# Attention operand stack packed to 51 rows, with its row of ones set by GpSimd at start-up

A Trainium2 kernel in raw Bass, reviewed for correctness before it was run.

## The reference

~~~python
import numpy as np
import jax
import jax.numpy as jnp
def _softmax(x, axis=-1):
    return jax.nn.softmax(x, axis=axis)
def _gelu(x):
    return jax.nn.gelu(x, approximate=True)
def _silu(x):
    return jax.nn.silu(x)
def _sigmoid(x):
    return jax.nn.sigmoid(x)
def _layernorm(x, axis=-1, eps=1e-05):
    m = jnp.mean(x, axis=axis, keepdims=True)
    v = jnp.var(x, axis=axis, keepdims=True)
    return (x - m) / jnp.sqrt(v + eps)
def _scatter_add(tgt, idx, src, axis=0):
    return tgt.at[idx].add(src)
def _segment_sum(src, seg, n):
    return jax.ops.segment_sum(src, seg, n)
kernel_name = 'mk_seq_postln_d1_jaxref_r8_7b682f'
def setup_inputs(seed: int=0):
    np.random.seed(seed)
    _w = jnp.asarray
    def _L0_attn_setup():
        import jax, jax.numpy as jnp
        import numpy as np
        D_MODEL = 128
        NUM_HEADS = 16
        D_K = D_MODEL // NUM_HEADS
        ROPE_THETA = 10000.0
        def _apply_rope(t):
            S, dk = (t.shape[-2], t.shape[-1])
            inv_freq = 1.0 / ROPE_THETA ** (jnp.arange(0, dk, 2) / dk)
            angles = jnp.outer(jnp.arange(S), inv_freq)
            cos = jnp.repeat(jnp.cos(angles), 2, axis=-1).astype(t.dtype)
            sin = jnp.repeat(jnp.sin(angles), 2, axis=-1).astype(t.dtype)
            t_even = t[..., 0::2]
            t_odd = t[..., 1::2]
            t_rot = jnp.stack([-t_odd, t_even], axis=-1).reshape(t.shape)
            return t * cos + t_rot * sin
        key = jax.random.key(seed)
        kx, kq, kk, kv, ko = jax.random.split(key, 5)
        B, S = (4, 256)
        std = (2.0 / (D_MODEL + D_MODEL)) ** 0.5
        def w(k):
            return jax.random.truncated_normal(k, -3.0, 3.0, (D_MODEL, D_MODEL), jnp.float32) * std
        return {'x': jax.random.normal(kx, (B, S, D_MODEL), jnp.float32), 'Wq': w(kq), 'Wk': w(kk), 'Wv': w(kv), 'Wo': w(ko)}
    _L0_attn_in = _L0_attn_setup()
    def _L0_ffn_setup():
        import jax, jax.numpy as jnp
        import numpy as np
        D, H, E, K, S = (128, 256, 8, 2, 1)
        B, L = (4, 256)
        key = jax.random.key(seed)
        ks = jax.random.split(key, 9)
        std = 0.02
        return {'x': jax.random.normal(ks[0], (B, L, D), dtype=jnp.float32), 'router_w': jax.random.normal(ks[1], (E, D), dtype=jnp.float32) * std, 'experts_bias': jnp.zeros((E,), dtype=jnp.float32), 'w1': jax.random.normal(ks[2], (E, D, H), dtype=jnp.float32) * std, 'w3': jax.random.normal(ks[3], (E, D, H), dtype=jnp.float32) * std, 'w2': jax.random.normal(ks[4], (E, H, D), dtype=jnp.float32) * std, 'sw1': jax.random.normal(ks[5], (S, D, H), dtype=jnp.float32) * std, 'sw3': jax.random.normal(ks[6], (S, D, H), dtype=jnp.float32) * std, 'sw2': jax.random.normal(ks[7], (S, H, D), dtype=jnp.float32) * std}
    _L0_ffn_in = _L0_ffn_setup()
    _d = {'L0_attn_x': _L0_attn_in['x'], 'L0_attn_Wq': _L0_attn_in['Wq'], 'L0_attn_Wk': _L0_attn_in['Wk'], 'L0_attn_Wv': _L0_attn_in['Wv'], 'L0_attn_Wo': _L0_attn_in['Wo'], 'L0_ffn_router_w': _L0_ffn_in['router_w'], 'L0_ffn_experts_bias': _L0_ffn_in['experts_bias'], 'L0_ffn_w1': _L0_ffn_in['w1'], 'L0_ffn_w3': _L0_ffn_in['w3'], 'L0_ffn_w2': _L0_ffn_in['w2'], 'L0_ffn_sw1': _L0_ffn_in['sw1'], 'L0_ffn_sw3': _L0_ffn_in['sw3'], 'L0_ffn_sw2': _L0_ffn_in['sw2']}
    _x0 = _d['L0_attn_x']
    _d['L0_attn_x'] = jax.random.normal(jax.random.fold_in(jax.random.key(seed), 1), (8, 512, 128), dtype=_x0.dtype)
    del _x0
    return _d
def reference(L0_attn_x, L0_attn_Wq, L0_attn_Wk, L0_attn_Wv, L0_attn_Wo, L0_ffn_router_w, L0_ffn_experts_bias, L0_ffn_w1, L0_ffn_w3, L0_ffn_w2, L0_ffn_sw1, L0_ffn_sw3, L0_ffn_sw2):
    def _L0_attn_ref(x, Wq, Wk, Wv, Wo):
        import jax, jax.numpy as jnp
        import numpy as np
        D_MODEL = 128
        NUM_HEADS = 16
        D_K = D_MODEL // NUM_HEADS
        ROPE_THETA = 10000.0
        def _apply_rope(t):
            S, dk = (t.shape[-2], t.shape[-1])
            inv_freq = 1.0 / ROPE_THETA ** (jnp.arange(0, dk, 2) / dk)
            angles = jnp.outer(jnp.arange(S), inv_freq)
            cos = jnp.repeat(jnp.cos(angles), 2, axis=-1).astype(t.dtype)
            sin = jnp.repeat(jnp.sin(angles), 2, axis=-1).astype(t.dtype)
            t_even = t[..., 0::2]
            t_odd = t[..., 1::2]
            t_rot = jnp.stack([-t_odd, t_even], axis=-1).reshape(t.shape)
            return t * cos + t_rot * sin
        B, S, D = x.shape
        H, dk = (NUM_HEADS, D_K)
        q = jnp.einsum('bsi,io->bso', x, Wq).reshape(B, S, H, dk).swapaxes(1, 2)
        k = jnp.einsum('bsi,io->bso', x, Wk).reshape(B, S, H, dk).swapaxes(1, 2)
        v = jnp.einsum('bsi,io->bso', x, Wv).reshape(B, S, H, dk).swapaxes(1, 2)
        q = _apply_rope(q)
        k = _apply_rope(k)
        scores = jnp.einsum('bhqd,bhkd->bhqk', q, k) / dk ** 0.5
        causal = jnp.tril(jnp.ones((S, S), dtype=bool))
        scores = jnp.where(causal, scores, -jnp.inf)
        attn = jax.nn.softmax(scores, axis=-1)
        out = jnp.einsum('bhqk,bhkd->bhqd', attn, v)
        out = out.swapaxes(1, 2).reshape(B, S, D)
        return jnp.einsum('bsi,io->bso', out, Wo)
    def _L0_ffn_ref(x, router_w, experts_bias, w1, w3, w2, sw1, sw3, sw2):
        import jax, jax.numpy as jnp
        import numpy as np
        D, H, E, K, S = (128, 256, 8, 2, 1)
        B, L = (4, 256)
        b, l, d = x.shape
        xf = x.reshape(-1, d)
        sg = jnp.einsum('td,sdh->tsh', xf, sw1)
        su = jnp.einsum('td,sdh->tsh', xf, sw3)
        shared_out = jnp.einsum('tsh,shd->td', jax.nn.silu(sg) * su, sw2)
        logits = xf @ router_w.T + experts_bias
        rw, sel = jax.lax.top_k(logits, K)
        rw = jax.nn.softmax(rw.astype(jnp.float32), axis=-1).astype(x.dtype)
        cw = (jax.nn.one_hot(sel, E, dtype=x.dtype) * rw[..., None]).sum(axis=1)
        g = jnp.einsum('td,edh->teh', xf, w1)
        u = jnp.einsum('td,edh->teh', xf, w3)
        eo = jax.nn.silu(g) * u
        moe_out = jnp.einsum('te,teh,ehd->td', cw, eo, w2)
        return (moe_out + shared_out).reshape(b, l, d)
    x = L0_attn_x
    x = _layernorm(x + _L0_attn_ref(x, L0_attn_Wq, L0_attn_Wk, L0_attn_Wv, L0_attn_Wo), axis=-1)
    x = _layernorm(x + _L0_ffn_ref(x, L0_ffn_router_w, L0_ffn_experts_bias, L0_ffn_w1, L0_ffn_w3, L0_ffn_w2, L0_ffn_sw1, L0_ffn_sw3, L0_ffn_sw2), axis=-1)
    return x
_drawn_inputs = setup_inputs
def setup_inputs(seed=0):
    import zlib
    import numpy as np
    out = dict(_drawn_inputs(seed))
    spreads = {'L0_ffn_experts_bias': (0.0, 0.8)}
    factors = {'L0_ffn_router_w': 8.0,
     'L0_ffn_w1': 8.0,
     'L0_ffn_w3': 8.0,
     'L0_ffn_w2': 8.0,
     'L0_ffn_sw1': 6.965,
     'L0_ffn_sw3': 6.879,
     'L0_ffn_sw2': 6.885}
    for name, (base, spread) in spreads.items():
        noise = np.random.default_rng([zlib.crc32(name.encode()), seed]).standard_normal(out[name].shape)
        drawn = base * np.exp(spread * noise) if base else spread * noise
        out[name] = jnp.asarray(drawn.astype(out[name].dtype))
    for name, factor in factors.items():
        out[name] = (out[name] * factor).astype(out[name].dtype)
    return out
~~~

## The kernel before

This version passed the check below.

Parts that the change does not touch are left out, as marked.

~~~python
from contextlib import ExitStack
import concourse.bass as bass
from concourse import mybir
ALU = mybir.AluOpType
ACT = mybir.ActivationFunctionType
F32 = mybir.dt.float32
BF16 = mybir.dt.bfloat16
F32R = mybir.dt.float32r
U32 = mybir.dt.uint32
AX_X = mybir.AxisListType.X
P = 128
NEG = -3.0e38
EPS = 1e-5
SLOTS = [(0, 0), (0, 1), (1, 0), (1, 1), (0, 2), (2, 0)]
VALUES_AT, V_AT = 2.51, 3.53
PREVIOUS = [(3.03, "heads_T", 0), (4.64, "norm", 0), (5.05, "heads_T", 1), (5.57, "norm", 1), (7.66, "out_T", 0),
            (8.42, "out", 0), (7.97, "ln1_stats", 0), (8.57, "ln1", 0), (9.32, "x1_T", 0),
            (9.16, "x1_split", 0), (11.45, "router", 0), (12.18, "weights", 0)]
NEXT = [(5.04, "x_T", 0), (6.01, "project", 0), (6.95, "project", 1), (8.45, "rope", 0), (10.6, "rest", 0),
        (11.92, "low", 0)]
MAX_AT = [(24.28, 36.36, 37.18), (7.0, 16.32, 16.98)]
UP_AT = (9.66, 22.15, 35.12, 47.0)
LAST_DOWN = 1.98
LAGS = (0.05, 0.05, 0.05, 1.16, 0.96)
def build_block(nc, x, wq, wk, wv, wo, cos, sin, ident, mask, iota, router, bias,
                w1, w3, w2, sw1, sw3, sw2, out):
    B, S, D = x.shape
    E, _, HID = w1.shape
    H = 16
    DK = D // H
    T = S // P
    SCALE = float(DK) ** -0.5
    HALVES = HID // P
    NE = E + 1
    CH = NE * HALVES
    KS = DK * len(SLOTS)
    KZ = 96
    KM = KZ + 3
    PER_PV = 4
    HH = H // 2
    MAX_UNITS = []
    for half in range(2):
        for i in range(T):
            stride = {0: 128, 1: 256, 2: 512, 3: 512}[i]
            n = S // stride
            MAX_UNITS += [(i, half * HH + h, n, stride) for h in range(0, HH, n)]
    NA = len(MAX_UNITS)
    NAH = NA // 2
    PAIRS = H // 2
    PAIR_UNITS = [[(0, 1, 0), (0, 3, 3 * P)], [(0, 0, 0)], [(1, 1, 0), (1, 3, 3 * P)], [(1, 0, 0)],
                  [(0, 2, 0), (1, 2, 2 * P)]]
    NU = len(PAIR_UNITS)
    NB = NU * PAIRS
    GROUPS = H // PER_PV
    UPG = NB // GROUPS
    PRING = 2 * UPG
    def first(s):
        return isinstance(s, int) and s == 0
    def last_one(s):
        return isinstance(s, int) and s == B - 1
    MU = T + 4 + NA
    assert MU % 2 == 0 and NAH % 2 == 0 and T % 2 == 0
    def project_use(s, n):
        return n if first(s) else PASS0 + MU * (s - 1) + T + n
    def max_use(s, u):
        if u < NAH:
            return 4 + u if first(s) else PASS0 + MU * (s - 1) + T + 4 + NAH + u
        return PASS0 + MU * s + T + (0 if last_one(s) else 4) + u - NAH
    def heads_use(s, t):
        return (PASS0 + MU * s + T + NAH if last_one(s) else PASS0 + MU * (s + 1)) + t
    PASS0 = 4 + NAH - T
    def steps(b):
        here = lambda lag: not isinstance(b, int) or 0 <= b - lag < B
        events = []
        def add(at, kind, n, lag):
            events.append((at, len(events), kind, n, lag))
        for v in range(NB):
            add(v, "scores", v, 0)
        for g in range(GROUPS - 1):
            add(VALUES_AT + UPG * (g + 1), "values", g, 0)
        add(VALUES_AT, "values", GROUPS - 1, 1)
        for at, kind, n in PREVIOUS:
            add(at, kind, n, 1)
        add(V_AT, "v", 0, 0)
        for at, kind, n in NEXT:
            add(at, kind, n, -1)
        for half, (begin, end, rows) in enumerate(MAX_AT):
            for k in range(NAH):
                add(begin + (end - begin) * k / (NAH - 1), "max", NAH * half + k, half - 1 if half == 0 else 0)
            add(rows, "max_rows", half, half - 1 if half == 0 else 0)
        for c in range(CH):
            k = min(int(c / (CH - 1) * (len(UP_AT) - 1)), len(UP_AT) - 2)
            at = UP_AT[k] + (UP_AT[k + 1] - UP_AT[k]) * (c / (CH - 1) * (len(UP_AT) - 1) - k)
            e = c // HALVES
            experts = [(0, "gate", c), (LAGS[0], "tanh", c), (LAGS[1], "up", c), (LAGS[2], "glu", c)]
            if c % HALVES == HALVES - 1:
                experts += [(LAGS[3], "down", e), (LAGS[4], "scale", e)]
            if c == CH - 1:
                experts += [(LAGS[4] + 0.5, "ln2_stats", 0), (LAGS[4] + 1.0, "ln2", 0)]
            for behind, kind, n in experts:
                lag = 1 + int((at + behind) // NB)
                alone = LAST_DOWN if last_one(b - lag) and kind in ("down", "scale") and c < CH - 1 else 0
                add((at + behind) % NB + alone, kind, n, lag)
        return [(kind, n, lag) for _, _, kind, n, lag in sorted(events) if here(lag)]
    with ExitStack() as ctx:
        def sb(name, shape, dt=F32):
            return ctx.enter_context(nc.sbuf_tensor(name, shape, dt))
        def sem(name):
            return ctx.enter_context(nc.semaphore(name))
        wq_sb = sb("wq_sb", [P, D]); wk_sb = sb("wk_sb", [P, D]); wv_sb = sb("wv_sb", [P, D])
        wo_sb = sb("wo_sb", [P, D])
        wqr_sb = sb("wqr_sb", [P, D]); wkr_sb = sb("wkr_sb", [P, D])
        cos_sb = sb("cos_sb", [P, S]); sin_sb = sb("sin_sb", [P, S])
        ident_sb = sb("ident_sb", [P, P]); mask_f = sb("mask_f", [P, P])
        ident_bf = sb("ident_bf", [P, P], BF16); mask_bf = sb("mask_bf", [P, P], BF16)
        iota_sb = sb("iota_sb", [P, E]); bias_sb = sb("bias_sb", [P, E]); router_sb = sb("router_sb", [P, E])
        w1_hi = sb("w1_hi", [P, NE, HID], F32R); w1_lo = sb("w1_lo", [P, NE, HID], F32R)
        w3_hi = sb("w3_hi", [P, NE, HID], F32R); w3_lo = sb("w3_lo", [P, NE, HID], F32R)
        w2_sb = sb("w2_sb", [P, NE, HALVES, D])
        minus_half = sb("minus_half", [P, T])
        x_t = sb("x_t", [P, T, D]); x_r = sb("x_r", [P, T, D]); xT = sb("xT", [P, S])
        qk = sb("qk", [P, 2, S]); rest = sb("rest", [P, 2, S])
        parts = sb("parts", [P, 3, 2, S], BF16)
        stack = sb("stack", [KM, 2, H, S], BF16)
        va = sb("va", [P, T, H, 32])
        negmax = sb("negmax", [P, H, T]); mrest = sb("mrest", [HH * T, P])
        mparts = sb("mparts", [HH * T, 3, P], BF16)
        probs = sb("probs", [P, PRING, S])
        ot = sb("ot", [P, GROUPS, S]); rden = sb("rden", [P, T, H]); on = sb("on", [P, T, D])
        onT = sb("onT", [P, S])
        r1 = sb("r1", [P, T, D]); stats = sb("stats", [P, T, 6]); mv = sb("mv", [P, T, 2])
        veps = sb("veps", [P, T]); rstd = sb("rstd", [P, T])
        x1 = sb("x1", [P, T, D]); x1T = sb("x1T", [P, S])
        x1T_hi = sb("x1T_hi", [P, S], F32R); x1T_lo = sb("x1T_lo", [P, S], F32R)
        logits = sb("logits", [P, T, E]); top = sb("top", [P, T, 8]); topi = sb("topi", [P, T, 8], U32)
        topf = sb("topf", [P, T, 2]); gap = sb("gap", [P, T]); egap = sb("egap", [P, T])
        den2 = sb("den2", [P, T]); rw = sb("rw", [P, T, 2])
        eq0 = sb("eq0", [P, T, E]); eq1 = sb("eq1", [P, T, E]); cw = sb("cw", [P, T, NE])
        th = sb("th", [P, 2, S]); gate = sb("gate", [P, 2, S]); hid = sb("hid", [P, 4, S])
        scaled = sb("scaled", [P, 2, T, D]); acc = sb("acc", [P, T, D])
        stats2 = sb("stats2", [P, T, 6]); mv2 = sb("mv2", [P, T, 2])
        veps2 = sb("veps2", [P, T]); rstd2 = sb("rstd2", [P, T])
        y_sb = sb("y_sb", [P, T, D])
        scratch = nc.dram_tensor("parts_scratch", [3, 2, P, S], BF16).ap()
        ps = ctx.enter_context(nc.psum_tensor("ps", [P, 8, S], F32))
        SC, M, PV, G, Y = 0, 2, 4, 5, 7
        ident_in = sem("ident_in"); qk_in = sem("qk_in"); first_in = sem("first_in"); w_in = sem("w_in"); x_in = sem("x_in"); setup_v = sem("setup_v"); setup_p = sem("setup_p")
        xT_ps = sem("xT_ps"); xT_sb = sem("xT_sb"); v_ps = sem("v_ps")
        part0 = sem("part0"); part1 = sem("part1"); part2 = sem("part2")
        rest_done = sem("rest_done"); va_sb = sem("va_sb")
        scr_out = sem("scr_out"); stacked = [sem("stacked_first_half"), sem("stacked_second_half")]
        m_filled = sem("m_filled"); m_used = sem("m_used"); maxT_ps = sem("maxT_ps"); max_split = sem("max_split")
        max_in = sem("max_in")
        st_ps = sem("st_ps"); exp_done = sem("exp_done"); masked = sem("masked"); pv_ps = sem("pv_ps")
        ot_sb = sem("ot_sb"); onT_ps = sem("onT_ps")
        onT_sb = sem("onT_sb"); wo_ps = sem("wo_ps"); r1_done = sem("r1_done"); xr_in = sem("xr_in"); qk_sb = sem("qk_sb")
        var1 = sem("var1"); rstd1_done = sem("rstd1_done"); x1_sb = sem("x1_sb"); x1T_ps = sem("x1T_ps")
        x1T_sb = sem("x1T_sb"); logit_ps = sem("logit_ps"); gap_done = sem("gap_done"); egap_done = sem("egap_done")
        w_hi = sem("w_hi"); w_lo = sem("w_lo"); x1T_high = sem("x1T_high"); x1T_low = sem("x1T_low")
        g_ps = sem("g_ps"); u_ps = sem("u_ps"); th_done = sem("th_done"); gate_done = sem("gate_done"); hid_done = sem("hid_done")
        y_ps = sem("y_ps"); scaled_done = sem("scaled_done"); acc_done = sem("acc_done")
        var2 = sem("var2"); rstd2_done = sem("rstd2_done"); y_sb_done = sem("y_sb_done"); out_done = sem("out_done")
        max_chain = sem("max_chain"); rden_done = sem("rden_done"); ln1_chain = sem("ln1_chain")
        route_chain = sem("route_chain"); ln2_chain = sem("ln2_chain"); logits_sb = sem("logits_sb")
        passed = sem("passed")
        def room(tile, n):
            return tile.rearrange("p a s -> p (a s)")[:, 0:n * HID].rearrange("p (e h) -> p e h", h=HID)
        def some(w, e0, e1):
            return w[e0:e1].rearrange("e d h -> d e h")
        half_e = E // 2
        staged = [(room(hid[:, :, :], E), w1_hi[:, 0:E, :], w1_lo[:, 0:E, :], some(w1, 0, E)),
                  (room(th[:, :, :], half_e), w3_hi[:, 0:half_e, :], w3_lo[:, 0:half_e, :], some(w3, 0, half_e)),
                  (room(gate[:, :, :], half_e), w3_hi[:, half_e:E, :], w3_lo[:, half_e:E, :], some(w3, half_e, E)),
                  (room(acc[:, :, :], 1), w1_hi[:, E:NE, :], w1_lo[:, E:NE, :], some(sw1, 0, 1)),
                  (room(x1[:, :, :], 1), w3_hi[:, E:NE, :], w3_lo[:, E:NE, :], some(sw3, 0, 1))]
        block = ctx.enter_context(nc.Block())
        STACK = 16 * 2 * len(SLOTS)
        FIRST_LOADS, W_LOADS = 6, 10
        def carry(eng):
            eng.sem_inc(passed, 1)
        def two_banks(f):
            return last_one(f)
        def gate_bank(f, c):
            return SC if two_banks(f) and c % 2 == 1 else G
        def later_passes(eng, run):
            run(1)
            with eng.Fori(2, B - 1) as b:
                run(b)
            run(B - 1)
            run(B)
            run(B + 1)
        @block.sync
        def _(sp):
            def load_x(b):
                if not first(b):
                    sp.wait_ge(xT_ps, b)
                    carry(sp)
                sp.dma_start(x_t[:, :, :], x[b].rearrange("(t p) d -> p t d", p=P)).then_inc(x_in, 16)
            def load_residual(b):
                if not first(b):
                    sp.wait_ge(r1_done, b)
                    carry(sp)
                sp.dma_start(x_r[:, :, :], x[b].rearrange("(t p) d -> p t d", p=P)).then_inc(xr_in, 16)
            def store_parts(s):
                sp.wait_ge(part2, s + 1)
                carry(sp)
                sp.wait_ge(part1, s + 1)
                carry(sp)
                if not first(s):
                    sp.wait_ge(stacked[0], s * STACK)
                    carry(sp)
                    sp.wait_ge(stacked[1], s * STACK)
                    carry(sp)
                sp.dma_start(scratch.rearrange("a c p n -> p a c n"), parts[:, :, :, :]).then_inc(scr_out, 16)
            def stack_parts(s, half):
                sp.wait_ge(scr_out, s * 16 + 16)
                carry(sp)
                if not first(s):
                    sp.wait_ge(st_ps, (s - 1) * NB + (half + 1) * NB // 2)
                    carry(sp)
                for k, both in enumerate(SLOTS):
                    for c, part in enumerate(both):
                        sp.dma_start(stack[DK * k:DK * k + DK, c, half * HH:(half + 1) * HH, :],
                                     scratch[part, c].rearrange("(d h) n -> d h n", h=H)[:, half * HH:(half + 1) * HH, :])\
                          .then_inc(stacked[half], 16)
            def stack_maxima(s, half):
                sp.wait_ge(max_split, 2 * s + half + 1)
                carry(sp)
                for a in range(3):
                    sp.dma_start(stack[KZ + a:KZ + a + 1, 0, half * HH:(half + 1) * HH, :]
                                 .rearrange("o h (t q) -> o (h t) q", q=P), mparts[:, a, :]).then_inc(max_in, 16)
            sp.dma_start(ident_sb[:, :], ident).then_inc(ident_in, 16)
            load_x(0)
            for dst, src in ((wq_sb, wq), (wk_sb, wk)):
                sp.dma_start(dst[:, :], src).then_inc(qk_in, 16)
            for dst, src in ((cos_sb, cos), (sin_sb, sin), (mask_f, mask),
                             (wv_sb, wv), (wo_sb, wo), (router_sb, router)):
                sp.dma_start(dst[:, :], src).then_inc(first_in, 16)
            store_parts(0)
            sp.wait_ge(setup_v, 7)
            stack_parts(0, 0)
            stack_parts(0, 1)
            sp.dma_start(iota_sb[:, :], iota).then_inc(w_in, 16)
            sp.dma_start(bias_sb[:, :], bias.rearrange("(o e) -> o e", o=1).broadcast_to([P, E])).then_inc(w_in, 16)
            for room, _, _, src in staged:
                sp.dma_start(room, src).then_inc(w_in, 16)
            for c in range(HALVES):
                sp.dma_start(w2_sb[:, 0:E, c, :], w2[:, c * P:(c + 1) * P, :].rearrange("e p d -> p e d")).then_inc(w_in, 16)
            sp.dma_start(w2_sb[:, E, :, :], sw2[0].rearrange("(c p) d -> p c d", p=P)).then_inc(w_in, 16)
            stack_maxima(0, 0)
            def run(b):
                following, current, previous, oldest = [not isinstance(b, int) or 0 <= b - lag < B for lag in (-1, 0, 1, 2)]
                if following:
                    load_x(b + 1)
                if previous:
                    load_residual(b - 1)
                if current and not first(b):
                    stack_parts(b, 1)
                if following:
                    store_parts(b + 1)
                if oldest:
                    sp.wait_ge(y_sb_done, (b - 2) * T + T)
                    carry(sp)
                    sp.dma_start(out[b - 2].rearrange("(t p) d -> p t d", p=P), y_sb[:, :, :]).then_inc(out_done, 16)
                if current:
                    stack_maxima(b, 1)
                if following:
                    stack_parts(b + 1, 0)
                    stack_maxima(b + 1, 0)
            run(0)
            later_passes(sp, run)
            sp.wait_ge(out_done, 16 * (B + 1))
            carry(sp)
        @block.gpsimd
        def _(pool):
            pool.memset(minus_half[:, :], -0.5).then_inc(setup_p, 1)
            pool.memset(va[:, :, :, :], 0.0).then_inc(setup_p, 1)
            pool.wait_ge(setup_p, 2)
            pool.memset(va[:, :, :, DK:DK + 1], 1.0).then_inc(setup_p, 1)
            pool.wait_ge(setup_p, 3)
            pool.memset(rstd[:, 0:1], 0.0).then_inc(scaled_done, 1)
            pool.memset(rstd[:, 1:2], 0.0).then_inc(out_done, 16)
            pool.memset(rstd[:, 2:3], 0.0).then_inc(acc_done, 1)
            pool.memset(rstd[:, 3:4], 0.0).then_inc(hid_done, 1)
            pool.memset(rstd2[:, 0:1], 0.0).then_inc(gate_done, 1)
            def mask_unit(b, v):
                pool.wait_ge(exp_done, b * NB + v + 1)
                carry(pool)
                blocks = PAIR_UNITS[v % NU]
                if len(blocks) == 2:
                    step = blocks[1][2]
                    area = probs[:, v % PRING, 0:step + P]
                    area = bass.AP(area.tensor, area.offset, [list(area.ap[0]), [step, 2], [1, P]])
                    pattern = [[0, 2], [1, P]]
                else:
                    area, pattern = probs[:, v % PRING, 0:P], [[1, P]]
                pool.affine_select(out=area, in_=area, compare_op=ALU.is_ge, fill=0.0, base=0,
                                   pattern=pattern, channel_multiplier=-1).then_inc(masked, 1)
            def add_expert(f, e):
                pool.wait_ge(scaled_done, f * NE + e + 2)
                pool.wait_ge(acc_done, f * NE + e + 1)
                pool.tensor_tensor(acc[:, :, :], x1[:, :, :] if e == 0 else acc[:, :, :],
                                   scaled[:, e % 2, :, :], ALU.add).then_inc(acc_done, 1)
            def rope_sum(s):
                pool.wait_ge(m_used, project_use(s, 3) + 1)
                pool.tensor_tensor(qk[:, :, :], qk[:, :, :], rest[:, :, :], ALU.add).then_inc(qk_sb, 1)
            def split_rest(s):
                pool.wait_ge(part0, s + 1)
                pool.tensor_tensor(rest[:, :, :], qk[:, :, :], parts[:, 0, :, :], ALU.subtract).then_inc(rest_done, 1)
            def split_low(s):
                pool.wait_ge(part1, s + 1)
                pool.tensor_tensor(parts[:, 2, :, :], rest[:, :, :], parts[:, 1, :, :], ALU.subtract).then_inc(part2, 1)
            def run(b):
                for kind, n, lag in steps(b):
                    s = b - lag
                    if kind == "scores":
                        mask_unit(s, n)
                    elif kind == "rope":
                        rope_sum(s)
                    elif kind == "rest":
                        split_rest(s)
                    elif kind == "low":
                        split_low(s)
                    elif kind == "scale":
                        add_expert(s, n)
# ... lines 326 to 341 left out
        def _(act):
# ... lines 343 to 349 left out
            def copy_xT(b):
                act.wait_ge(xT_ps, b + 1)
                if not first(b):
                    act.wait_ge(v_ps, b)
                act.activation(xT[:, :], ps[:, PV, :], ACT.Copy).then_inc(xT_sb, 1)
            def split_high(b):
                if not first(b):
# ... lines 357 to 362 left out
            def store_v(b):
                if not first(b):
                    act.wait_ge(pv_ps, b * GROUPS)
                act.wait_ge(v_ps, b + 1)
                act.activation(va[:, :, :, 0:DK], ps[:, PV, :].rearrange("p (t h d) -> p t h d", t=T, h=H),
                               ACT.Copy).then_inc(va_sb, 1)
# ... lines 369 to 404 left out
        def _(pe):
            def x_transposes(s):
# ... lines 407 to 409 left out
                for t in range(T):
                    last = pe.transpose(ps[:, PV, t * P:(t + 1) * P], x_t[:, t, :], ident_sb[:, :])
                last.then_inc(xT_ps, 1)
            def project(s, c):
                if c == 0:
                    pe.wait_ge(xT_sb, s + 1)
                for n, w in enumerate(((wq_sb, wqr_sb), (wk_sb, wkr_sb))[c]):
                    use = project_use(s, 2 * c + n)
# ... lines 418 to 420 left out
            def project_v(s):
# ... lines 422 to 425 left out
                for t in range(T):
                    last = pe.matmul(ps[:, PV, t * P:(t + 1) * P], xT[:, t * P:(t + 1) * P], wv_sb[:, :],
                                     start=True, stop=True)
                last.then_inc(v_ps, 1)
            def max_unit(s, u):
                i, h0, n, stride = MAX_UNITS[u]
# ... lines 432 to 435 left out
                for k in range(n):
                    at = k * stride
                    w = (i + 1) * P
                    pe.matmul(unit[:, at:at + w], stack[0:KZ, 0, h0 + k, i * P:(i + 1) * P],
                              stack[0:KZ, 1, h0 + k, 0:w], start=True, stop=False)
                    last = pe.matmul(unit[:, at + w - P:at + w], ident_bf[:, :], mask_bf[:, :],
                                     start=False, stop=True)
# ... lines 443 to 452 left out
            def scores_unit(s, v):
# ... lines 454 to 458 left out
                for k, j, at in PAIR_UNITS[v % NU]:
                    h = 2 * (v // NU) + k
                    last = pe.matmul(unit[:, at:at + S - j * P], stack[0:KM, 1, h, j * P:(j + 1) * P],
                                     stack[0:KM, 0, h, j * P:S], start=True, stop=True)
                last.then_inc(st_ps, 1)
            def weighted_values(s, g):
                pe.wait_ge(masked, s * NB + UPG * (g + 1))
                if g == 0:
# ... lines 467 to 469 left out
                    else:
                        pe.wait_ge(xT_sb, 2)
                elif g == 1:
                    pe.wait_ge(max_split, 2 * s + 2)
# ... lines 474 to 493 left out
            def out_transposes(s):
# ... lines 495 to 498 left out
                else:
                    pe.wait_ge(xT_sb, s + 3)
                for t in range(T):
                    pe.wait_ge(m_used, heads_use(s, t) + 1)
# ... lines 503 to 543 left out
                if e == 0:
                    pe.wait_ge(logits_sb, f + 1)
                else:
                    pe.wait_ge(scaled_done, f * NE + e + 1)
                for t in range(T):
                    for half in range(HALVES):
                        c = e * HALVES + half
                        last = pe.matmul(ps[:, Y, t * P:(t + 1) * P], hid[:, c % 4, t * P:(t + 1) * P],
                                         w2_sb[:, e, half, :], start=(half == 0), stop=(half == HALVES - 1))
                last.then_inc(y_ps, 1)
            def run(b):
                for kind, n, lag in steps(b):
                    s = b - lag
                    if kind == "max":
                        max_unit(s, n)
                    elif kind == "max_rows":
                        max_rows(s, n)
                    elif kind == "scores":
                        scores_unit(s, n)
                    elif kind == "values":
                        weighted_values(s, n)
                    elif kind == "x_T":
                        x_transposes(s)
                    elif kind == "project":
                        project(s, n)
                    elif kind == "v":
                        project_v(s)
                    elif kind == "heads_T":
                        heads_transposes(s, n)
                    elif kind == "out_T":
                        out_transposes(s)
                    elif kind == "out":
                        project_out(s)
                    elif kind == "x1_T":
                        x1_transposes(s)
                    elif kind == "router":
                        route(s)
                    elif kind == "gate":
                        up_gate(s, n)
                    elif kind == "up":
                        up(s, n)
                    elif kind == "down":
                        down(s, n)
            pe.wait_ge(ident_in, 16)
            x_transposes(0)
            pe.wait_ge(qk_in, 32)
            pe.wait_ge(setup_v, 4)
            project(0, 0)
            project(0, 1)
            pe.wait_ge(setup_v, 9)
            pe.wait_ge(setup_p, 3)
            pe.wait_ge(first_in, 16 * FIRST_LOADS)
            for u in range(NAH):
                max_unit(0, u)
            max_rows(0, 0)
            run(0)
            pe.wait_ge(w_in, 16 * W_LOADS)
            later_passes(pe, run)
        @block.vector
        def _(dve):
            dve.wait_ge(qk_in, 32)
            for src, dst in ((wq_sb, wqr_sb), (wk_sb, wkr_sb)):
                s4 = src[:, :].rearrange("p (a e h) -> p a e h", e=2, h=H)
                d4 = dst[:, :].rearrange("p (a e h) -> p a e h", e=2, h=H)
                dve.tensor_scalar(d4[:, :, 0, :], s4[:, :, 1, :], -1.0, None, ALU.mult).then_inc(setup_v, 1)
                dve.tensor_copy(d4[:, :, 1, :], s4[:, :, 0, :]).then_inc(setup_v, 1)
            def link(ins, semaphore, value):
                ins.then_inc(semaphore, 1)
                dve.wait_ge(semaphore, value)
            def rope_products(s, c):
                if not first(s):
                    dve.wait_ge(part2, s)
                for n, (dst, table) in enumerate(((qk, cos_sb), (rest, sin_sb))):
                    dve.wait_ge(m_filled, project_use(s, 2 * c + n) + 1)
                    dve.tensor_tensor(dst[:, c, :], ps[:, M + n, :], table[:, :], ALU.mult).then_inc(m_used, 1)
            def max_unit(s, u):
                i, h0, n, stride = MAX_UNITS[u]
                dve.wait_ge(m_filled, max_use(s, u) + 1)
                unit = ps[:, M + u % 2, :].rearrange("p (h s) -> p h s", s=stride)
                dve.tensor_reduce(negmax[:, h0:h0 + n, i], unit[:, :, 0:(i + 1) * P], AX_X, ALU.max,
                                  negate=True).then_inc(m_used, 1)
            def split_max(s, half):
                k = 2 * s + half
                dve.wait_ge(maxT_ps, k + 1)
                mT = ps[0:HH * T, PV, 0:P]
                link(dve.tensor_copy(mparts[:, 0, :], mT), max_chain, 3 * k + 1)
                link(dve.tensor_tensor(mrest[:, :], mT, mparts[:, 0, :], ALU.subtract), max_chain, 3 * k + 2)
                link(dve.tensor_copy(mparts[:, 1, :], mrest[:, :]), max_chain, 3 * k + 3)
                dve.tensor_tensor(mparts[:, 2, :], mrest[:, :], mparts[:, 1, :], ALU.subtract).then_inc(max_split, 1)
            def values_out(s, g):
                dve.wait_ge(pv_ps, s * GROUPS + g + 1)
                dve.tensor_copy(ot[:, g, :], ps[:, PV, :]).then_inc(ot_sb, 1)
            def normalize(s, pair):
                tiles = (2 * pair, 2 * pair + 1)
                for t in tiles:
                    dve.wait_ge(m_filled, heads_use(s, t) + 1)
                    oq = ps[:, M + t % 2, :].rearrange("p (h c) -> p h c", c=32)
                    ins = dve.reciprocal(rden[:, t, :], oq[:, :, DK])
                link(ins, rden_done, 2 * s + pair + 1)
# ... lines 643 to 708 left out
            ROUTE = 9
# ... lines 710 to 721 left out
            def scale_expert(f, e):
                dve.wait_ge(y_ps, f * NE + e + 1)
                if e >= 2:
                    dve.wait_ge(acc_done, f * NE + e)
                dve.tensor_tensor(scaled[:, e % 2, :, :], ps[:, Y, :].rearrange("p (t d) -> p t d", t=T),
                                  cw[:, :, e:e + 1].broadcast_to([P, T, D]), ALU.mult).then_inc(scaled_done, 1)
            def layernorm2_stats(f):
                dve.wait_ge(acc_done, f * NE + NE + 1)
                layernorm_stats(f, acc, stats2, mv2, veps2, ln2_chain, var2)
            def layernorm2_end(f):
                dve.wait_ge(out_done, f * 16 + 16)
                layernorm_end(f, acc, mv2, rstd2, rstd2_done, y_sb, y_sb_done)
            def run(b):
                for kind, n, lag in steps(b):
                    s = b - lag
                    if kind == "max":
                        max_unit(s, n)
                    elif kind == "max_rows":
                        split_max(s, n)
                    elif kind == "values":
                        values_out(s, n)
                    elif kind == "project":
                        rope_products(s, n)
                    elif kind == "norm":
                        normalize(s, n)
                    elif kind == "ln1_stats":
                        layernorm1_stats(s)
                    elif kind == "ln1":
                        layernorm1_end(s)
                    elif kind == "router":
                        route(s)
                    elif kind == "weights":
                        route_weights(s)
                    elif kind == "x1_split":
                        split_x1T(s)
                    elif kind == "glu":
                        gated(s, n)
                    elif kind == "scale":
                        scale_expert(s, n)
                    elif kind == "ln2_stats":
                        layernorm2_stats(s)
                    elif kind == "ln2":
                        layernorm2_end(s)
            dve.wait_ge(first_in, 16 * FIRST_LOADS)
            rope_products(0, 0)
            rope_products(0, 1)
            dve.wait_ge(ident_in, 16)
            dve.tensor_copy(ident_bf[:, :], ident_sb[:, :]).then_inc(setup_v, 1)
            dve.tensor_copy(mask_bf[:, :], mask_f[:, :]).then_inc(setup_v, 1)
            dve.memset(stack[32:64, :, :, :], 0.0).then_inc(setup_v, 1)
            dve.memset(stack[64:KZ, :, :, :], 0.0).then_inc(setup_v, 1)
            dve.memset(stack[KZ:KM, 1, :, :], 1.0).then_inc(setup_v, 1)
            for u in range(NAH):
                max_unit(0, u)
            split_max(0, 0)
            run(0)
            dve.wait_ge(w_in, 16 * W_LOADS)
            for w, high, _, _ in staged:
                dve.tensor_copy(high, w).then_inc(w_hi, 1)
            later_passes(dve, run)
_INS = ["x", "wq", "wk", "wv", "wo", "cos", "sin", "ident", "mask", "iota", "router", "bias",
        "w1", "w3", "w2", "sw1", "sw3", "sw2"]
def kernel(L0_attn_x, L0_attn_Wq, L0_attn_Wk, L0_attn_Wv, L0_attn_Wo, L0_ffn_router_w, L0_ffn_experts_bias,
           L0_ffn_w1, L0_ffn_w3, L0_ffn_w2, L0_ffn_sw1, L0_ffn_sw3, L0_ffn_sw2):
    import numpy as np
    import concourse.bacc as bacc
    from concourse.bass_utils import run_bass_kernel_spmd
    B, S, D = L0_attn_x.shape
    H, E = 16, L0_ffn_w1.shape[0]
    dk = D // H
    inv_freq = (1.0 / 10000.0 ** (np.arange(0, dk, 2, dtype=np.float32) / np.float32(dk))).astype(np.float32)
    angles = np.outer(np.arange(S, dtype=np.float32), inv_freq).astype(np.float32)
    table = lambda f: np.repeat(np.repeat(f(angles).astype(np.float32), 2, axis=1).T, H, axis=0)
    by_dim = lambda w: np.asarray(w).reshape(D, H, dk).transpose(0, 2, 1).reshape(D, D)
    arrays = {
        "x": L0_attn_x, "wq": by_dim(L0_attn_Wq), "wk": by_dim(L0_attn_Wk), "wv": L0_attn_Wv, "wo": L0_attn_Wo,
        "cos": table(np.cos), "sin": table(np.sin), "ident": np.eye(P, dtype=np.float32),
        "mask": np.triu(np.full((P, P), NEG, np.float32), 1),
        "iota": np.tile(np.arange(E, dtype=np.float32), (P, 1)),
        "router": np.asarray(L0_ffn_router_w).T, "bias": L0_ffn_experts_bias,
        "w1": L0_ffn_w1, "w3": L0_ffn_w3, "w2": L0_ffn_w2, "sw1": L0_ffn_sw1, "sw3": L0_ffn_sw3, "sw2": L0_ffn_sw2,
    }
    arrays = {f"in_{k}": np.ascontiguousarray(v) for k, v in arrays.items()}
    nc = bacc.Bacc("TRN2", target_bir_lowering=False, num_devices=1)
    args = [nc.dram_tensor(f"in_{k}", arrays[f"in_{k}"].shape, mybir.dt.from_np(arrays[f"in_{k}"].dtype),
                           kind="ExternalInput").ap() for k in _INS]
    out = nc.dram_tensor("out", (B, S, D), F32, kind="ExternalOutput").ap()
    build_block(nc, *args, out)
    r = run_bass_kernel_spmd(nc, [arrays], core_ids=[0])
    return r.results[0]["out"]
~~~

## The change

The stacked bf16 operand for the scores holds 48 rows of split query and key parts. The version before padded them with zeros to row 96, so that the three rows of ones could be written at an allowed start partition. The change drops the padding and puts the maxima and ones at rows 48 to 50. GpSimd fills partitions 32 to 63 of the key side with bf16 ones, two per fp32 word, before the part DMAs overwrite rows 32 to 47. This removes three DVE memsets from the start-up path and shortens the contraction from 99 rows to 51.

~~~diff
--- before.py
+++ after.py
@@ -1,5 +1,6 @@
 from contextlib import ExitStack
+import numpy as np
 import concourse.bass as bass
 from concourse import mybir
 ALU = mybir.AluOpType
 ACT = mybir.ActivationFunctionType
@@ -10,8 +11,9 @@
 AX_X = mybir.AxisListType.X
 P = 128
 NEG = -3.0e38
 EPS = 1e-5
+TWO_ONES = float(np.array([0x3F803F80], np.uint32).view(np.float32)[0])
 SLOTS = [(0, 0), (0, 1), (1, 0), (1, 1), (0, 2), (2, 0)]
 VALUES_AT, V_AT = 2.51, 3.53
 PREVIOUS = [(3.03, "heads_T", 0), (4.64, "norm", 0), (5.05, "heads_T", 1), (5.57, "norm", 1), (7.66, "out_T", 0),
             (8.42, "out", 0), (7.97, "ln1_stats", 0), (8.57, "ln1", 0), (9.32, "x1_T", 0),
@@ -33,9 +35,9 @@
     HALVES = HID // P
     NE = E + 1
     CH = NE * HALVES
     KS = DK * len(SLOTS)
-    KZ = 96
+    KZ = 48
     KM = KZ + 3
     PER_PV = 4
     HH = H // 2
     MAX_UNITS = []
@@ -120,9 +122,9 @@
         minus_half = sb("minus_half", [P, T])
         x_t = sb("x_t", [P, T, D]); x_r = sb("x_r", [P, T, D]); xT = sb("xT", [P, S])
         qk = sb("qk", [P, 2, S]); rest = sb("rest", [P, 2, S])
         parts = sb("parts", [P, 3, 2, S], BF16)
-        stack = sb("stack", [KM, 2, H, S], BF16)
+        stack = sb("stack", [64, 2, H, S], BF16)
         va = sb("va", [P, T, H, 32])
         negmax = sb("negmax", [P, H, T]); mrest = sb("mrest", [HH * T, P])
         mparts = sb("mparts", [HH * T, 3, P], BF16)
         probs = sb("probs", [P, PRING, S])
@@ -144,9 +146,9 @@
         scratch = nc.dram_tensor("parts_scratch", [3, 2, P, S], BF16).ap()
         ps = ctx.enter_context(nc.psum_tensor("ps", [P, 8, S], F32))
         SC, M, PV, G, Y = 0, 2, 4, 5, 7
         ident_in = sem("ident_in"); qk_in = sem("qk_in"); first_in = sem("first_in"); w_in = sem("w_in"); x_in = sem("x_in"); setup_v = sem("setup_v"); setup_p = sem("setup_p")
-        xT_ps = sem("xT_ps"); xT_sb = sem("xT_sb"); v_ps = sem("v_ps")
+        ones_set = sem("ones_set"); xT_ps = sem("xT_ps"); xT_sb = sem("xT_sb"); v_ps = sem("v_ps")
         part0 = sem("part0"); part1 = sem("part1"); part2 = sem("part2")
         rest_done = sem("rest_done"); va_sb = sem("va_sb")
         scr_out = sem("scr_out"); stacked = [sem("stacked_first_half"), sem("stacked_second_half")]
         m_filled = sem("m_filled"); m_used = sem("m_used"); maxT_ps = sem("maxT_ps"); max_split = sem("max_split")
@@ -236,9 +238,9 @@
             for dst, src in ((cos_sb, cos), (sin_sb, sin), (mask_f, mask),
                              (wv_sb, wv), (wo_sb, wo), (router_sb, router)):
                 sp.dma_start(dst[:, :], src).then_inc(first_in, 16)
             store_parts(0)
-            sp.wait_ge(setup_v, 7)
+            sp.wait_ge(ones_set, 1)
             stack_parts(0, 0)
             stack_parts(0, 1)
             sp.dma_start(iota_sb[:, :], iota).then_inc(w_in, 16)
             sp.dma_start(bias_sb[:, :], bias.rearrange("(o e) -> o e", o=1).broadcast_to([P, E])).then_inc(w_in, 16)
@@ -272,8 +274,9 @@
             sp.wait_ge(out_done, 16 * (B + 1))
             carry(sp)
         @block.gpsimd
         def _(pool):
+            pool.memset(stack[32:64, 1, :, :].bitcast(F32), TWO_ONES).then_inc(ones_set, 1)
             pool.memset(minus_half[:, :], -0.5).then_inc(setup_p, 1)
             pool.memset(va[:, :, :, :], 0.0).then_inc(setup_p, 1)
             pool.wait_ge(setup_p, 2)
             pool.memset(va[:, :, :, DK:DK + 1], 1.0).then_inc(setup_p, 1)
@@ -589,9 +592,9 @@
             pe.wait_ge(qk_in, 32)
             pe.wait_ge(setup_v, 4)
             project(0, 0)
             project(0, 1)
-            pe.wait_ge(setup_v, 9)
+            pe.wait_ge(setup_v, 6)
             pe.wait_ge(setup_p, 3)
             pe.wait_ge(first_in, 16 * FIRST_LOADS)
             for u in range(NAH):
                 max_unit(0, u)
@@ -767,11 +770,8 @@
             rope_products(0, 1)
             dve.wait_ge(ident_in, 16)
             dve.tensor_copy(ident_bf[:, :], ident_sb[:, :]).then_inc(setup_v, 1)
             dve.tensor_copy(mask_bf[:, :], mask_f[:, :]).then_inc(setup_v, 1)
-            dve.memset(stack[32:64, :, :, :], 0.0).then_inc(setup_v, 1)
-            dve.memset(stack[64:KZ, :, :, :], 0.0).then_inc(setup_v, 1)
-            dve.memset(stack[KZ:KM, 1, :, :], 1.0).then_inc(setup_v, 1)
             for u in range(NAH):
                 max_unit(0, u)
             split_max(0, 0)
             run(0)
~~~

## The check

The check is the build for the chip, then a run in the instruction-level simulator with its race detector on. The run must end, and the outputs must be finite and agree with the reference within bounds. The ways it can end:

A. it passes
B. a data race: two accesses to the same memory (SBUF, PSUM or DRAM) that nothing orders, a PSUM bank conflict among them
C. a semaphore race: a wait that different increments can meet, or an increment or clear that is not ordered with a wait and can change what the wait sees
D. deadlock or hang: instructions wait on each other for ever, whether the build finds the cycle, the simulator stops, or the run times out
E. NaN or inf turns up in an output or on the way
F. wrong values: finite, but they differ from the reference by more than the check allows
G. a read of memory that was never written or still holds another tile's data, or an access out of bounds
H. the build refuses the kernel: no space, an operand or instruction that the hardware rules do not allow, or a check of the builder such as low-precision accumulation
I. the chip stops the program with an error

## The review, before the run

**Ones pattern.** bf16 1.0 is 0x3F80, so `TWO_ONES` is the fp32 whose two halves are both 1.0. It is a normal number, and Python's float carries it without rounding. An fp32 memset therefore leaves 1.0 in both halves of each word. `stack[32:64, 1, :, :].bitcast(F32)` covers 8192 bf16, or 4096 words, per partition. It begins 16384 bytes into the row, so its offset keeps 4-byte alignment, and the innermost run of 512 is even. The only doubt is whether `bitcast` accepts a change of element size on this sliced view. If it does not, the build stops.

**Memset against the part DMAs.** The memset writes rows 32–63 of side 1, and `stack_parts` then rewrites rows 32–47 of that side. `sp.wait_ge(ones_set, 1)` stands before both `stack_parts(0, 0)` and `stack_parts(0, 1)`, where the old `setup_v` wait stood. `ones_set` has one increment and one wait. The memset is Pool's first instruction and waits for nothing, so no cycle forms.

**Memset against PE.** This place deserves the least trust. PE no longer waits directly for the ones: `pe.wait_ge(setup_v, 6)` covers only the rotated weights, `ident_bf` and `mask_bf`. Rows 48–50 of side 1 are first read by `scores_unit`. The chain is memset, `ones_set`, SP, part DMAs, `stacked`, PE. PE's wait on the part DMAs is in lines left out. The earlier version needed the same order for rows 0–47 and passed the race check, so it must exist. Both halves of the heads are stacked after `ones_set`, so the chain covers every head.

**`setup_v` counts.** The four weight rotations give 4 and the two bf16 copies give 6. The three removed memsets were 7 to 9. The visible waits are now 4 and 6, both reachable. A wait for 7 or more hidden in the omitted lines would hang, but ACT has no visible reason to hold one. `setup_p` still counts to 3.

**Edges lost with the old waits.** SP no longer waits for DVE before loading `iota_sb`, `bias_sb`, the staged weights and `w2_sb`. Those are first writes to their buffers, and the staging rooms `hid`, `th`, `gate`, `acc` and `x1` have no visible earlier user. Later reuse of `stack`, `scratch` and `x_t` keeps its own waits on `st_ps`, `stacked` and `xT_ps`.

**Uninitialised rows.** Six slots of eight rows fill 0–47 on both sides. `max_unit` reads `stack[0:KZ, ...]`, exactly those rows. `scores_unit` reads 0–50. Side 0 rows 48–50 come from `stack_maxima`, as rows 96–98 did, and side 1 rows 48–50 come from the memset. Rows 51–63 of side 0 stay unwritten, but no visible matmul reads them. No stale row enters a sum.

**Reuse over passes.** Side 1 rows 48–50 are never rewritten, because later `stack_parts` calls touch only rows 0–47. The maxima rows are rewritten after SP has passed the `st_ps` wait for the same half. `STACK` is still 16·2·6 = 192, matching twelve DMAs per half.

**Operand rules.** Engine access starts at partition 32 for the memset and 0 for the matmuls. Only DMAs start at 48, 49 and 50. K of 48 and 51 with both operands at partition 0 is as ordinary as the old 99. The 48-row matmul and the 128-row mask matmul in one accumulation group overlap in rows, and the Trainium skill's TensorE page says matmuls complete in program order. The old column layout and start flags are unchanged.

**Space.** `stack` remains 32 KiB per partition, and the change adds one semaphore.

**Numerics.** The removed rows were zeros on both sides. The max rows still multiply exact ones, so the scores keep the same terms.

Chances: A 87%, B 4%, C 1%, D 2%, E 1%, F 1%, G 1%, H 3%, I 0%.

Forecast: A

## The result

The version failed with a data race.

~~~text
RaceCondition: Serialization hazard (Pool instruction with Q7 core 0 writing SBUF partitions 32-47 then Pool instruction with Q7 core 2 writing SBUF partitions 32-47): the earlier instruction is Pool instruction #5 and engine Pool is only synchronized with Pool instructions through #4 when the current instruction issues; two Q7 cores both reading, or both writing, the same 16 SBUF partitions at the same time can corrupt data and hang the Pool engine (seen on trn2 hardware). Make the Pool engine wait for the earlier instruction's completion before it issues the current one.
Earlier instruction:
I-361 :  PL Memset out=[dt.float32@stack_set+266240:[[8192, 32], [1, 4096]]] mode=Const constant=1065369472  update:S[ones_set]++1
Current instruction:
I-362 :  PL Memset out=[dt.float32@minus_half_set:[[4, 128], [1, 4]]] mode=Const constant=3204448256  update:S[setup_p]++1
~~~

## The repair

A later version passed the same check. Against the failing version:

~~~diff
--- before.py
+++ after.py
@@ -269,19 +269,18 @@
                 if following:
                     stack_parts(b + 1, 0)
                     stack_maxima(b + 1, 0)
             run(0)
             later_passes(sp, run)
             sp.wait_ge(out_done, 16 * (B + 1))
             carry(sp)
         @block.gpsimd
         def _(pool):
-            pool.memset(stack[32:64, 1, :, :].bitcast(F32), TWO_ONES).then_inc(ones_set, 1)
             pool.memset(minus_half[:, :], -0.5).then_inc(setup_p, 1)
             pool.memset(va[:, :, :, :], 0.0).then_inc(setup_p, 1)
             pool.wait_ge(setup_p, 2)
             pool.memset(va[:, :, :, DK:DK + 1], 1.0).then_inc(setup_p, 1)
             pool.wait_ge(setup_p, 3)
             pool.memset(rstd[:, 0:1], 0.0).then_inc(scaled_done, 1)
             pool.memset(rstd[:, 1:2], 0.0).then_inc(out_done, 16)
             pool.memset(rstd[:, 2:3], 0.0).then_inc(acc_done, 1)
             pool.memset(rstd[:, 3:4], 0.0).then_inc(hid_done, 1)
@@ -598,18 +597,19 @@
             pe.wait_ge(first_in, 16 * FIRST_LOADS)
             for u in range(NAH):
                 max_unit(0, u)
             max_rows(0, 0)
             run(0)
             pe.wait_ge(w_in, 16 * W_LOADS)
             later_passes(pe, run)
         @block.vector
         def _(dve):
+            dve.memset(stack[32:64, 1, :, :].bitcast(F32), TWO_ONES).then_inc(ones_set, 1)
             dve.wait_ge(qk_in, 32)
             for src, dst in ((wq_sb, wqr_sb), (wk_sb, wkr_sb)):
                 s4 = src[:, :].rearrange("p (a e h) -> p a e h", e=2, h=H)
                 d4 = dst[:, :].rearrange("p (a e h) -> p a e h", e=2, h=H)
                 dve.tensor_scalar(d4[:, :, 0, :], s4[:, :, 1, :], -1.0, None, ALU.mult).then_inc(setup_v, 1)
                 dve.tensor_copy(d4[:, :, 1, :], s4[:, :, 0, :]).then_inc(setup_v, 1)
             def link(ins, semaphore, value):
                 ins.then_inc(semaphore, 1)
                 dve.wait_ge(semaphore, value)
~~~

## Which parts matter

Each of these was run through the same check:

- only the part of the repair at lines 278 to 278 (from `pool.memset(stack[32:64, 1, :, :].bitcast(F32), TWO_ONES).then_inc(one`) of the failing version: deadlocked ("DeadlockException: Deadlock detected! / simulate(): machine quiescent with 24 timeline(s) still parked — deadlock: /   core 0 I-1145: parked on SemWait { wait: SyncWait { sync_type: semaphore, id: 124, ant_name: Some("st_ps"), wait_mode: sem_ge_imm, wait_value: Some(1), wait_reg: None }, receive_overhead_ns: 8 }")
- only the part of the repair at lines 607 to 607 (from `dve.wait_ge(qk_in, 32)`) of the failing version: failed with a data race, as before

## Why

The fault is the first line the change gives GpSimd, `pool.memset(stack[32:64, 1, :, :].bitcast(F32), TWO_ONES).then_inc(ones_set, 1)`, followed directly by `pool.memset(minus_half[:, :], -0.5).then_inc(setup_p, 1)`. No wait stands between them.

The tool prints the two as I-361 and I-362. The first output is `stack_set+266240:[[8192, 32], [1, 4096]]`. A row of `stack` is 8192 fp32 words, and 32 · 8192 + 4096 = 266240, so the write begins at partition 32, half-way along the row, and covers 32 partitions. Its constant 1065369472 is 0x3F803F80, the intended pair of bf16 ones. The second output is `minus_half`, 128 partitions from 0.

The two memsets share no byte. The conflict is over which Q7 core writes which partitions. By the message, core 0 writes partitions 32-47 in the first memset and core 2 writes 32-47 in the second. This fits a division of sixteen partitions per core counted from the instruction's start: a start at 32 gives core 0 the partitions that core 2 has in an instruction starting at 0. Cores 1 and 3 would meet the same way on 48-63, though the message does not name them.

Program order does not separate the two. The Trainium skill's GPSIMD Engine Reference page says that a core begins its share of the next Pool instruction as soon as its own share is done. On that division core 2 has no partitions to write in the 32-partition memset, so it may begin `minus_half` while core 0 is still writing. The increment of `ones_set` is awaited only by SP, in `sp.wait_ge(ones_set, 1)`, and never by Pool itself. Hence the message's "only synchronized with Pool instructions through #4" when the earlier one is #5.

The version before had no such pair at start-up. Its start-up Pool memsets all cover tiles of `P` partitions from 0, so each core always met its own partitions.

The repair moves the memset to VectorE, as the first line of its block. VectorE has no Q7 cores, and the start-up memsets left on Pool again all start at partition 0. This is a cure: the clashing pair is gone, not hidden. SP's wait on `ones_set` still orders the ones before the part DMAs.

The runs of the parts show that both lines are needed. With only the deletion, nothing increments `ones_set`. SP's `sp.wait_ge(ones_set, 1)` stands before `stack_parts(0, 0)`, so SP stops there with no increment left to come, and no DMA of `stack_parts` is issued. The printed waiter wants `st_ps` at 1, which `scores_unit` increments only after reading `stack`. PE's waits on the DMAs, and the waiter's engine, are not visible. With only the VectorE line added, the Pool pair remains, and the run fails with a data race as before.

The drop of `KZ` to 48, the 64-row `stack`, the bit pattern and the lowered `setup_v` count are not the fault; the passing version keeps them all.

A Pool wait on `ones_set` before `minus_half`, as the message advises, should also separate the two; not run. The evidence does not settle whether the following `va` memset would have been reported too, since only one hazard is printed.

## On a chip

Yes, it could do harm: the tool message says that two Q7 cores writing the same 16 partitions at once can corrupt data and hang the Pool engine, and that this was seen on trn2 hardware. The skill's GPSIMD page supports the overlap in time, but nothing shown says how often this pair would strike.

## The review in hindsight

What was missing is a check of Pool against itself. "The memset is Pool's first instruction and waits for nothing, so no cycle forms." is right about cycles, but the review looked from the memset only towards SP and PE, and did not ask whether Pool's own next instruction was ordered behind it. The later line "Engine access starts at partition 32 for the memset" checked that the start was allowed and went no further.

The code showed the pair: `stack[32:64, ...]` on the first Pool line, `minus_half[:, :]` over 128 partitions on the next, with no `pool.wait_ge` between. It was the only start-up Pool memset not starting at partition 0. The division of cores by offset from the start is not spelled out plainly anywhere before the tool message, but the absence of a barrier between Pool instructions is. Race got 4 %, and the place given least trust, the ones against PE, was not where it failed.

The rest holds up: the passing version keeps the bit pattern, the `bitcast`, the row ranges, the `setup_v` count and SP's `ones_set` wait.

## What to carry to other kernels

When an instruction is moved to GpSimd, compare its start partition and partition count with those of the Pool instructions around it. If the starts differ, different Q7 cores may touch the same 16 partitions, and even writes to unrelated tensors then need a wait on the earlier one's completion. A semaphore that only another engine waits on does not by itself order Pool's next instruction behind the one that increments it. A constant fill over a partial partition range may go to VectorE instead, as in the passing version, with its order against the other engines checked again.
